# Gated graph layer with normalisation and two-expert routed feed-forward

A Trainium2 kernel in raw Bass, and a series of changes to it. Each change is traced through the code, then its result is given.

The first phase walks `CHUNKS` groups of eight graphs. The tensor engine forms the neighbour products, gates and expert logits, the scalar engine applies scales and sigmoids, the vector engine computes the normalisation factors and finds each token's two experts, and GpSimd scatters finished token rows into the DRAM buffer `rows`. From the routing counts the vector engine then builds a table of row addresses and weight codes. In the second phase the sync engine reads that table and loads rows, weights and biases for `UNITS` tiles of 256 tokens in two passes, one per chosen expert. Order comes from hand-placed semaphores, including the one behind `own`, which counts the vector instructions wrapped in it.

## The inputs

The reference program's inputs, by name, type and shape:

~~~text
x: float32 [128, 128, 128]
adj: float32 [128, 128]
L0_gnn_edge_bias: float32 [128, 128]
L0_gnn_gate_weight: float32 [128, 1]
L0_gnn_bias_gate: float32 [128, 1]
L0_gnn_out_edge_bias: float32 [128, 128]
L0_gnn_out_gate_weight: float32 [128, 1]
L0_gnn_out_bias_gate: float32 [128, 1]
L0_gnn_loop_gate: float32 [128, 1]
L0_ffn_Wg: float32 [128, 8]
L0_ffn_bg: float32 [8]
L0_ffn_W1: float32 [8, 128, 512]
L0_ffn_b1: float32 [8, 512]
L0_ffn_W2: float32 [8, 512, 128]
L0_ffn_b2: float32 [8, 128]
~~~

## The kernel

This version passes the check below. Parts that the changes do not touch are left out, as marked.

~~~python
from contextlib import ExitStack
import concourse.bass as bass
from concourse import mybir
F32 = mybir.dt.float32
F32R = mybir.dt.float32r
BF16 = mybir.dt.bfloat16
I32 = mybir.dt.int32
U32 = mybir.dt.uint32
ALU = mybir.AluOpType
ACT = mybir.ActivationFunctionType
AX_X = mybir.AxisListType.X
P = 128
G = 8
E = 8
EPS = 1e-5
RSQRT_SEED = float(0x5F3759DF)
TILE = 256
BLK = TILE // P
ROW = 2 * P + 4
W_AT, NEXT_AT, TOKEN_AT = 2 * P, 2 * P + 2, 2 * P + 3
PASSES = 2
NREG = PASSES * E
BIG = float(1 << 23)
class Turn:
    def __init__(self, group, step, unroll, total):
        self.group, self.step, self.unroll, self.total = group, step, unroll, total
        self.index = group * unroll + step
    def back(self, n):
        return Turn(self.group, self.step - n, self.unroll, self.total)
    def on(self, n):
        return Turn(self.group, self.step + n, self.unroll, self.total)
    def slot(self, ring):
        assert self.unroll % ring == 0
        return self.step % ring
    @property
    def real(self):
        return not isinstance(self.index, int) or 0 <= self.index < self.total
def wait_turn(eng, sem, each, turn, more):
    value = turn.group * (each * turn.unroll) + (each * turn.step + more)
    if not isinstance(value, int) or value > 0:
        eng.wait_ge(sem, value)
def wait_slot(eng, sems, each, turn, more):
    ring = len(sems)
    s = turn.slot(ring)
    wait_turn(eng, sems[s], each, Turn(turn.group, (turn.step - s) // ring, turn.unroll // ring, 0), more)
class Own:
    def __init__(self, eng, sem):
        self.eng, self.sem, self.n = eng, sem, 0
    def __call__(self, ins):
        ins.then_inc(self.sem, 1)
        self.n += 1
        return self.n
    def sync(self, until=None):
        until = self.n if until is None else until
        if until > 0:
            self.eng.wait_ge(self.sem, until)
def program(nc, x, x_turned, adj, edges, gate_weights, gate_biases, Wg, bg, W1, W2, biases, out):
    N, NB, D = x.shape
    H = W1.shape[2]
    assert N == P and D == P and NB % (4 * G) == 0 and W1.shape[1] == E
    FC = H // P
    CHUNKS = NB // G
    TOKENS = NB * N
    NU = TOKENS // TILE + E - 2
    UNITS = PASSES * NU
    HIGH = (E - 2) * TOKENS
    NROWS = 2 * (E - 1) * TOKENS + 2 * TILE
    UA, UT = 4, 16
    WR, BR, GR, AHEAD = 2, 8, 16, 4
    EARLY = [2 * AHEAD, 3 * AHEAD]
    IN, BACK = 3, 2
    LATE = 1
    PART = CHUNKS - 4
    RING = 5
    assert CHUNKS % UA == 0 and E == 8 and NU <= P and 16 * NROWS < 1 << 24
    LAG = 6
    TURNS = CHUNKS + LAG
    CUT = NU // UT
    LOAD_SPANS = [(1, CUT), (CUT + 1, UNITS // UT)]
    BLANK = NROWS - 2 * TILE
    def unit_at(k):
        return Turn(k // UT, k % UT, UT, UNITS)
    ALL = 48 * (UNITS // 48 + 1)
    def unit(k):
        return Turn(0, k, ALL, UNITS)
    def bank_of_outputs(k):
        return 5 + 2 * (k + BACK) % 3
    def bank_of_rows(k):
        return 5 + (2 * (k - IN) + 1) % 3
    w_dram = nc.dram_tensor("w_split", (E, 2, P, 2 * H), F32).ap()
    rows = nc.dram_tensor("rows", (NROWS, ROW), F32).ap()
    out_rows = out.rearrange("b n d -> (b n) d")
    with ExitStack() as ctx:
        def sb(name, shape, dt=F32):
            return ctx.enter_context(nc.sbuf_tensor(name, list(shape), dt))
        def sem(name):
            return ctx.enter_context(nc.semaphore(name))
        bank = ctx.enter_context(nc.psum_tensor("bank", [P, 8, 512], F32))
# ... lines 99 to 216 left out
        def ps_h(t, half):
            return bank[:, (2 * t.index + half) % 3, :].rearrange("p (c m) -> p c m", m=TILE)
        def ps_y(t):
            return bank[:, 3 + t.slot(2), 0:TILE]
        def ps_o(t):
            return bank[:, bank_of_outputs(t.index), 0:TILE].rearrange("p (j m) -> p j m", j=BLK)
        def ps_x(t):
            return bank[:, bank_of_rows(t.index), 0:TILE]
# ... lines 225 to 294 left out
        N_CONST = 19
        block = ctx.enter_context(nc.Block())
        @block.sync
        def _(sp):
            def load_x(t):
                if t.real:
                    wait_turn(sp, s_x1, 1, t.back(4), 1)
                    b = t.index * G
                    sp.dma_start(xs[:, t.slot(4)], x[:, bass.ds(b, G), :]).then_inc(s_x[t.slot(4)], 16)
                    wait_turn(sp, s_gate, 1, t, -1)
                    sp.dma_start(x_t[:, t.slot(2)], x_turned[:, bass.ds(b, G), :]).then_inc(s_xt_in[t.slot(2)], 16)
            def load_w(k):
                layer, e = k // (E // 2), 2 * (k % (E // 2))
                sp.dma_start(w_raw[k], (W1, W2)[layer][:, e:e + 2, :]).then_inc(s_wl[k], 16)
            def split_at(k):
                layer, e = k // (E // 2), 2 * (k % (E // 2))
                return w_dram[e:e + 2, layer].rearrange("e p h -> p e h")
            def store_hi(k):
                sp.wait_ge(s_whi, k + 1)
                sp.dma_start(split_at(k)[:, :, 0:H], w_hi[k].bitcast(F32)).then_inc(s_ws, 16)
            def store_lo(k):
                sp.wait_ge(s_wlo, k + 1)
                sp.dma_start(split_at(k)[:, :, H:2 * H], w_raw[k]).then_inc(s_wlo_out if k < 4 else s_ws, 16)
            def chunk_of(k):
                return Turn(k // UA, k % UA, UA, CHUNKS)
            def clear(first, until):
                for c in range(first, until):
                    sp.dma_start(rows[c * TOKENS:c * TOKENS + TILE].rearrange("(p j) k -> p j k", j=BLK),
                                 zero.unsqueeze(1).to_broadcast([P, BLK, ROW])).then_inc(s_blank, 16)
            load_x(chunk_of(0))
            sp.dma_start(adj_s[:], adj).then_inc(s_adjin, 16)
# ... lines 326 to 334 left out
            load_x(chunk_of(4))
            for k in range(4):
                store_lo(k)
            load_x(chunk_of(5))
            clear(0, 7)
            load_x(chunk_of(6))
            clear(7, 2 * (E - 1) + 1)
            load_x(chunk_of(7))
            for k in range(4):
                store_hi(k)
            load_x(chunk_of(8))
            for k in range(4, E):
                store_lo(k)
# ... lines 348 to 351 left out
                load_x(chunk_of(k))
            sp.wait_ge(s_ws, 16 * (2 * E - 4))
            sp.wait_ge(s_wlo_out, 16 * 4)
            for k in range(WR):
                for layer, dst in enumerate((w1_t, w2_t)):
                    sp.dma_start(dst[:, k].bitcast(F32).rearrange("p k h -> p (k h)"), w_dram[0, layer]).then_inc(s_pre, 16)
            sp.wait_ge(s_blank, 16 * (2 * (E - 1) + 1))
            sp.wait_ge(s_pre, 16 * 2 * WR)
            sp.wait_ge(s_tab, 1)
            MOST = 16 * BLANK + 2 * E - 1
            def entries(column, first, n, most, least=0):
                _, values = nc.values_load_multi_w_load_instructions(
                    table[column:column + 1, bass.ds(first, n)], engines=[mybir.EngineType.SP], min_val=least, max_val=most,
                    skip_runtime_bounds_check_because="VectorE makes the table's entries from counts that lie in these bounds")
                return values
            def codes(first, n):
                k = int(not isinstance(first, int) or first >= NU)
                return entries(k, first - k * NU, n, MOST)
            def rows_in(t, both):
                if t.real:
                    at = sp.snap(both >> 4, min_val=0, max_val=BLANK + 1)
                    g = t.slot(GR)
                    wait_slot(sp, s_out, 16 * BLK, t, 0)
                    sp.dma_start(got[:, g].rearrange("p j k -> p (j k)"),
                                 rows[bass.ds(at, TILE)].rearrange("(p j) k -> p (j k)", j=BLK)).then_inc(s_got[g], 16)
            def layer_in(t, code_, layer):
                if t.real:
                    held, new = sp.snap(code_ & 8, min_val=0, max_val=8), sp.snap(code_ & 7, min_val=0, max_val=E - 1)
                    k = t.slot(WR)
                    dst, sems = ((w1_t, s_w1), (w2_t, s_w2))[layer]
                    sp.to_reg(new)
                    with sp.If_ne(sp.to_reg(held), 8):
                        if layer == 0:
                            wait_turn(sp, s_mm1, 2, t, 2 - 2 * WR)
                        else:
                            wait_turn(sp, s_mm2, 1, t, 1 - WR)
                        sp.dma_start(dst[:, k].bitcast(F32).rearrange("p k h -> p (k h)"),
                                     w_dram[bass.ds(new, 1), layer].rearrange("a p h -> (a p) h")).then_inc(sems[k], 16)
                    with sp.Else():
                        wait_slot(sp, sems, 16, t, 0)
                        sp.sem_inc(sems[k], 16)
            def biases_in(t, code_):
                if t.real:
                    new = sp.snap(code_ & 7, min_val=0, max_val=E - 1)
                    k = t.slot(BR)
                    wait_turn(sp, s_y, 1, t, 1 - BR)
                    sp.dma_start(b_t[:, k], biases[bass.ds(new, 1)].rearrange("a p k -> (a p) k")).then_inc(s_bt[k], 16)
            def step(t, now, then, rows_too=True):
                if then is not None:
                    layer_in(t.on(1), then, 0)
                    biases_in(t.on(1), then)
                layer_in(t, now, 1)
                if rows_too:
                    rows_in(t.on(AHEAD), now)
            def first_pass(until):
                early = entries(PASSES, 0, AHEAD, MOST)
                least = entries(2 * PASSES + 1, 0, EARLY[0], CHUNKS - PART + 1, 1)
                for i in range(4):
                    sp.wait_ge(s_row[i], 16 * G * PART // 4)
                def ready(k):
                    if k == AHEAD:
                        sp.wait_ge(s_land, 2)
                    sp.wait_ge(s_land, least[k] & 7)
                for k in range(AHEAD):
                    ready(k)
                    rows_in(unit_at(k), early[k])
                now = codes(0, until + 1)
                layer_in(unit_at(0), now[0], 0)
                biases_in(unit_at(0), now[0])
                for k in range(until):
                    step(unit_at(k), now[k], now[k + 1], rows_too=False)
                    if k + AHEAD < EARLY[0]:
                        ready(k + AHEAD)
                    elif k + AHEAD == EARLY[0]:
                        sp.wait_ge(s_land, CHUNKS - PART + 1)
                    rows_in(unit_at(k + AHEAD), now[k])
            def between_passes(first, until):
                now = codes(first, NU - first)
                early = entries(PASSES + 1, 0, AHEAD, MOST)
                needs = entries(2 * PASSES, 0, EARLY[1], NU + 1, 1)
                after = codes(NU, until - NU + 1)
                now = now + after
                for k in range(until - first):
                    step(unit_at(first + k), now[k], now[k + 1], rows_too=False)
                    ahead = first + k + AHEAD - NU
                    if ahead >= 0:
                        if ahead < EARLY[1]:
                            sp.wait_ge(s_landed, needs[ahead] & 127)
                        else:
                            sp.wait_ge(s_landed, NU + 1)
                    rows_in(unit_at(first + k + AHEAD), early[ahead] if 0 <= ahead < AHEAD else now[k])
            def group(g, k):
                now = entries(k, g * UT - k * NU, UT + 1, MOST)
                for i in range(UT):
                    step(Turn(g, i, UT, UNITS), now[i], now[i + 1])
            def written_out(first, until):
                now = codes(first, until - first)
                for k in range(first, until):
                    i = k - first
                    step(unit_at(k), now[i], now[i + 1] if k + 1 < until else None)
            first_pass(LOAD_SPANS[0][0] * UT)
            with sp.Fori(*LOAD_SPANS[0]) as g:
                group(g, 0)
            between_passes(LOAD_SPANS[0][1] * UT, LOAD_SPANS[1][0] * UT)
            with sp.Fori(*LOAD_SPANS[1]) as g:
                group(g, 1)
            written_out(LOAD_SPANS[1][1] * UT, UNITS)
            for i in range(GR):
                sp.wait_ge(s_out[i], 16 * BLK * ((UNITS + GR - 1 - i) // GR))
        @block.gpsimd
        def _(pool):
            own = Own(pool, s_pool)
            pool.memset(ident[:], 0.0).then_inc(s_const, 1)
            pool.memset(ones_b[:], 1.0).then_inc(s_const, 1)
            pool.memset(keep[:], 1.0).then_inc(s_const, 1)
            pool.memset(mean_m[:], 1.0 / D).then_inc(s_const, 1)
            pool.memset(zero, 0.0).then_inc(s_const, 1)
            pool.memset(keep_c[:], 1.0).then_inc(s_const, 1)
            pool.memset(region[:], 0.0).then_inc(s_const, 1)
            pool.memset(code[:], 0.0).then_inc(s_const, 1)
            pool.iota(iota_i[:], pattern=[[1, E]], base=0, channel_multiplier=0).then_inc(s_const, 1)
            pool.iota(node_i[:], pattern=[[0, 1]], base=0, channel_multiplier=1).then_inc(s_const, 1)
            pool.iota(token_of[:], pattern=[[N, NB]], base=0, channel_multiplier=1).then_inc(s_const, 1)
            pool.iota(slot_i[:], pattern=[[1, BLK]], base=0, channel_multiplier=BLK).then_inc(s_const, 1)
            for k in range(PASSES):
                pool.memset(start_f[:, k:k + 1], float(k * HIGH - TOKENS) + 7 / 16).then_inc(s_const, 1)
            pool.wait_ge(s_const, 14)
            pool.affine_select(out=ident[:], in_=ident[:], pattern=[[-1, P]], compare_op=ALU.not_equal,
                               fill=1.0, base=0, channel_multiplier=1).then_inc(s_const, 1)
            pool.affine_select(out=before[:], in_=ones_b[:], pattern=[[1, P]], compare_op=ALU.is_gt,
                               fill=0.0, base=0, channel_multiplier=-1).then_inc(s_const, 1)
            pool.memset(keep[:, :, 0:1], 0.0).then_inc(s_const, 1)
            pool.memset(keep_c[:, :, 0:1], 0.0).then_inc(s_const, 1)
            for e in range(1, E):
# ... lines 486 to 489 left out
            def scatter_rows(t):
                if t.real:
                    wait_turn(pool, s_slot, 1, t, 1)
                    wait_turn(pool, s_rw, 1, t, 1)
                    r = t.index % RING
                    landing = s_row[t.index % 4] if t.index < PART else s_late[t.index - PART]
# ... lines 496 to 499 left out
            def split_lo(k):
                pool.wait_ge(s_whi, k + 1)
                for e in range(2):
                    last = pool.tensor_tensor(w_raw[k][:, e].bitcast(F32R), w_raw[k][:, e], w_hi[k][:, e].bitcast(F32), ALU.subtract)
                last.then_inc(s_wlo, 1)
# ... lines 505 to 514 left out
            def landed(t):
                wait_slot(pool, s_out, 16 * BLK, t, 16 * BLK)
                pool.sem_inc(s_landed, 1)
# ... lines 518 to 534 left out
        def _(act):
# ... lines 536 to 540 left out
            def split_hi(k):
                act.wait_ge(s_wl[k], 16)
                for e in range(2):
                    last = act.activation(w_hi[k][:, e], w_raw[k][:, e], ACT.Copy)
                last.then_inc(s_whi, 1)
# ... lines 546 to 555 left out
            def times_in(t, halves):
                if t.real:
                    wait_turn(act, s_sig, 1, t, 1)
                    for k in halves:
                        wait_turn(act, s_pin, 2, t, k + 1)
                        wait_turn(act, s_oread, 2, t, k - 1)
                        for b in range(4 * k, 4 * k + 4):
                            last = act.activation(t_in[:, b, :], ps_in[:, k, b % 4, :], ACT.Copy, scale=sig[:, t.slot(2), 0, b:b + 1])
                        last.then_inc(s_tin, 1)
            def loop_terms(t, k):
                if t.real:
                    wait_turn(act, s_tout, 2, t, k - 1)
                    for b in range(4 * k, 4 * k + 4):
                        last = act.activation(t_loop[:, b, :], hs[:, t.slot(2), b, :], ACT.Copy, scale=sig[:, t.slot(2), 2, b:b + 1])
                    last.then_inc(s_loop, 1)
            def norm1(t, turn_):
                if t.real:
# ... lines 573 to 575 left out
                    for b in range(G):
                        last = act.activation(hs[:, t.slot(2), b, :], xs[:, t.slot(4), b, :], ACT.Identity,
                                              scale=rstd[:, 0, b:b + 1], bias=shift[:, 0, b:b + 1])
                        if b % 4 == 3:
                            last.then_inc(s_h, 1)
            def norm2(t, turn_):
                if t.real:
                    wait_turn(act, s_norms, 1, turn_, 0)
                    for b in range(G):
                        last = act.activation(row[:, t.index % RING, b, 0:P], row[:, t.index % RING, b, P:2 * P], ACT.Identity,
                                              scale=rstd[:, 1, b:b + 1], bias=shift[:, 1, b:b + 1])
                        if b % 4 == 3:
                            last.then_inc(s_h2, 1)
            def copy_t(t, s_from, s_done_, dst, s_free):
                if t.real:
                    wait_turn(act, s_free, 1, t, 0)
                    for k in range(2):
                        wait_turn(act, s_from, 2, t, k + 1)
                        act.activation(dst[:, 4 * k:4 * k + 4, :], ps_t[:, k], ACT.Copy).then_inc(s_done_, 1)
            def row_weights(t):
                if t.real:
                    wait_turn(act, s_margin, 1, t, 1)
                    act.activation(row[:, t.index % RING, :, W_AT], margin[:], ACT.Sigmoid)
                    act.activation(row[:, t.index % RING, :, W_AT + 1], margin[:], ACT.Sigmoid, scale=-1.0).then_inc(s_rw, 1)
            def turn(t):
                norm1(t.back(1), t)
                gates(t.back(1))
                times_in(t.back(2), [1])
                loop_terms(t.back(2), 0)
                norm2(t.back(4), t)
                loop_terms(t.back(2), 1)
                times_in(t.back(1), [0])
                copy_t(t.back(4), s_h2t_ps, s_h2t, h2T, s_logit)
                row_weights(t.back(5))
                if isinstance(t.index, int) and 1 <= t.index <= 4:
                    for k in range(2 * t.index - 2, 2 * t.index):
                        split_hi(k)
            act.wait_ge(s_const, N_CONST)
            act.activation(warm[:], start_f[:], ACT.Sigmoid)
            act.activation(ident_r[:], ident[:], ACT.Copy).then_inc(s_adj, 1)
            for k in range(TURNS):
                turn(Turn(k // UA, k % UA, UA, CHUNKS))
            act.activation(warm[:], start_f[:], ACT.Gelu)
            def tile_hi(t):
                wait_turn(act, s_xt, 1, t, 1)
                act.activation(in_hi[:, t.slot(IN)], ps_x(t), ACT.Copy).then_inc(s_inhi, 1)
            def gelu(t):
                s, w = t.slot(2), t.slot(BR)
                wait_turn(act, s_hlo, 1, t, -1)
# ... lines 625 to 631 left out
            def copy_y(t):
                w = t.slot(BR)
                wait_turn(act, s_mm2, 1, t, 1)
                wait_turn(act, s_o, 1, t, 1 - BACK)
                act.activation(y_t[:, t.slot(BACK), :], ps_y(t), ACT.Identity, bias=b_t[:, w, FC:FC + 1]).then_inc(s_y, 1)
            units = range(UNITS)
            for k in units[:IN]:
                tile_hi(unit(k))
            for k in units:
                if k - LATE - 1 in units:
                    copy_y(unit(k - LATE - 1))
                gelu(unit(k))
                if k + IN in units:
                    tile_hi(unit(k + IN))
            for k in units[-LATE - 1:]:
                copy_y(unit(k))
        @block.vector
        def _(dve):
            own = Own(dve, s_dve)
            dve.wait_ge(s_const, N_CONST)
            dve.tensor_copy(iota_f[:], iota_i[:]).then_inc(s_iota, 1)
            dve.tensor_copy(node_f[:, 0:1], node_i[:]).then_inc(s_iota, 1)
            dve.tensor_scalar(node_f[:, 1:2], node_i[:], float(AHEAD), None, ALU.add).then_inc(s_iota, 1)
            dve.tensor_scalar(node_f[:, 2:3], node_i[:], -float(WR), None, ALU.add).then_inc(s_iota, 1)
            dve.memset(node_least[:, 0:2], 0.0).then_inc(s_iota, 1)
            dve.tensor_scalar(node_least[:, 2:3], node_i[:], -float(WR), 0.0, ALU.add, ALU.min).then_inc(s_iota, 1)
            dve.tensor_copy(slot_f[:], slot_i[:]).then_inc(s_iota, 1)
            def matrices():
                dve.wait_ge(s_adjc, 1)
                own(dve.scalar_tensor_tensor(out=tmp_m[:, 1, :], in0=adj_s[:], scalar=0.0, in1=adj_s[:], op0=ALU.is_le, op1=ALU.mult))
                own.sync()
                own(dve.scalar_tensor_tensor(out=tmp_m[:, 0, :], in0=adj_t[:], scalar=0.0, in1=adj_t[:], op0=ALU.is_le, op1=ALU.mult))
                own.sync()
                own(dve.scalar_tensor_tensor(out=adj_out[:], in0=adj_s[:], scalar=0.0, in1=tmp_m[:, 1, :], op0=ALU.is_gt, op1=ALU.add))
                own(dve.scalar_tensor_tensor(out=adj_in[:], in0=adj_t[:], scalar=0.0, in1=tmp_m[:, 0, :], op0=ALU.is_gt, op1=ALU.add))
                own.sync()
                own(dve.tensor_tensor(tmp_m[:, 0, :], adj_in[:], adj_t[:], ALU.mult))
                own(dve.tensor_tensor(tmp_m[:, 1, :], adj_out[:], adj_t[:], ALU.mult))
                own.sync()
                dve.tensor_copy(adj_in[:], tmp_m[:, 0, :]).then_inc(s_adj, 1)
                dve.tensor_copy(adj_out[:], tmp_m[:, 1, :]).then_inc(s_adj, 1)
                dve.wait_ge(s_small, 16 * 5)
                for k in range(2):
                    src = eb[:, k, :].unsqueeze(1).to_broadcast([P, 4, P])
                    own(dve.tensor_copy(eb_hi[:, k], src))
                    own.sync()
                    dve.tensor_tensor(eb_lo[:, k], src, eb_hi[:, k].bitcast(F32), ALU.subtract).then_inc(s_adj, 1)
            def centre():
                dve.wait_ge(s_mean, 1)
                dve.tensor_tensor(gate_wc[:], gate_w[:], ps_mean, ALU.subtract).then_inc(s_centred, 1)
            def place_ranks(t):
                if t.real:
                    wait_turn(dve, s_rank, 1, t, 1)
                    dve.tensor_tensor(ranked[:], ps_rank, hot[:, :, 1:G + 1], ALU.mult).then_inc(s_rread, 1)
            def place_rows(t):
                if t.real:
                    dve.tensor_copy(row_i[:, t.index % RING, :, TOKEN_AT], token_of[:, bass.ds(t.index * G, G)])
                    by_pass = ranked[:].rearrange("p (k e) g -> p k g e", e=E)
                    wait_turn(dve, s_rread, 1, t, 1)
                    with nc.allow_low_precision(reason="whole numbers, one of them not zero"):
                        dve.tensor_reduce(slot_low[:, t.index % RING, :], by_pass[:, 0], AX_X, ALU.add)
                        dve.tensor_reduce(row_i[:, t.index % RING, :, NEXT_AT], by_pass[:, 1], AX_X, ALU.add).then_inc(s_slot, 1)
            def turn(t, before_):
                one, mid, two, rt_, pl = t, t.back(2), t.back(3), t.back(5), t.back(LAG)
                norms = one.real or two.real
# ... lines 697 to 699 left out
                def sums(kind, src, b):
                    return dve.bn_stats(stats[:, kind, b:b + 2, :].rearrange("p g k -> p (g k)"),
                                        src[:, b:b + 2].rearrange("p g d -> p d g"))
# ... lines 703 to 740 left out
                def add_loop(k):
                    if mid.real:
                        wait_turn(dve, s_oread, 2, mid, 1 + k)
                        wait_turn(dve, s_loop, 2, mid, 1 + k)
                        half = slice(4 * k, 4 * k + 4)
                        dve.tensor_tensor(t_sum[:, half, :], t_sum[:, half, :], t_loop[:, half, :], ALU.add).then_inc(s_tout, 1)
                def find(b):
                    if rt_.real:
                        return dve.max_index(top_at[:, b, :], top[:, b, :], logit[:, b, :])
# ... lines 750 to 824 left out
                if norms:
# ... lines 826 to 828 left out
                    else:
                        dve.wait_ge(s_h, 2 * CHUNKS)
                    wait_turn(dve, s_h2, 2, two, 0)
                    at = own(dve.scalar_tensor_tensor(out=rstd[:], in0=c, scalar=1.5 * 0.375, in1=y, op0=ALU.add, op1=ALU.mult))
                if rt_.real:
                    if rt_.index == PART:
                        dve.tensor_copy(part[:], count[:, :, G]).then_inc(s_part, 1)
                        dve.wait_ge(s_part, 1)
                    own.sync(hotted)
                    dve.tensor_tensor_scan(count[:].rearrange("p c g -> p (c g)"), keep[:].rearrange("p c g -> p (c g)"),
                                           hot[:].rearrange("p c g -> p (c g)"), 0.0, ALU.mult, ALU.add).then_inc(s_hot, 1)
                times_out(6)
                if norms:
                    own.sync(at)
                    dve.scalar_tensor_tensor(out=shift[:], in0=mean, scalar=-1.0, in1=rstd[:],
                                             op0=ALU.mult, op1=ALU.mult).then_inc(s_norms, 1)
                times_out(7)
                if t.index == 0:
                    centre()
                    matrices()
                if one.real:
                    wait_turn(dve, s_gate, 1, one, 1)
                    wait_turn(dve, s_sig, 1, one, 0)
                    dve.tensor_tensor(gate[:], ps_gate[:, :, 0:3].rearrange("p g k -> p k g"),
                                      rstd[:, 0].unsqueeze(1).to_broadcast([P, 3, G]), ALU.mult).then_inc(s_gnorm, 1)
                until = own.n
                add_loop(1)
                return until
            dve.wait_ge(s_adjt, 1)
            dve.tensor_copy(adj_t[:], ps_t[:, 0, 0, :]).then_inc(s_adjc, 1)
            own(dve.memset(count[:], 0.0))
            own(dve.memset(stats[:], 1.0))
            own.sync()
            until = own.n
            for k in range(TURNS - 1):
                until = turn(Turn(k // UA, k % UA, UA, CHUNKS), until)
            own.sync()
            dve.wait_ge(s_tot, 1)
            dve.wait_ge(s_iota, 7)
            tiles, cnt, upto, base, dcnt = (cls[:, i] for i in range(5))
            own(dve.tensor_scalar(cls_i[:, 0], ps_tot, TILE - 1.0, None, ALU.add))
            own(dve.tensor_copy(cnt, ps_tot))
            own(dve.tensor_copy(part_of[:, 0], ps_part[:, 0]))
            own(dve.tensor_scalar(row_of[:, :, 0], node_f[:], float(TILE), None, ALU.mult))
            own.sync()
            own(dve.tensor_scalar(cls_i[:, 1], cls_i[:, 0], TILE.bit_length() - 1, None, ALU.logical_shift_right))
            own(dve.tensor_copy(dcnt[:, :, 0:1], cnt[:, :, 0:1]))
            own(dve.tensor_tensor(dcnt[:, :, 1:E], cnt[:, :, 1:E], cnt[:, :, 0:E - 1], ALU.subtract))
            own.sync()
            own(dve.tensor_copy(tiles, cls_i[:, 1]))
# ... lines 879 to 881 left out
            own(dve.tensor_tensor_scan(upto.rearrange("p k e -> p (k e)"), keep_c[:].rearrange("p k e -> p (k e)"),
                                       tiles.rearrange("p k e -> p (k e)"), 0.0, ALU.mult, ALU.add))
            own.sync()
            own(dve.tensor_tensor(base, upto, tiles, ALU.subtract))
            own.sync()
            own(dve.tensor_scalar(last_unit[:], upto[:, :, E - 1], -1.0, None, ALU.add))
            own(dve.tensor_scalar(blank_units[:], upto[:, 1, E - 1:E], -1.0, float(NU), ALU.mult, ALU.add))
            own(dve.tensor_scalar(base_row[:], base, float(TILE), None, ALU.mult))
            own.sync()
            own(dve.tensor_scalar(node_to[:, :, 0], node_f[:], last_unit[:, 0:1], None, ALU.min))
            own(dve.tensor_scalar(row_of[:, :, 1], node_f[:], blank_units[:], float(TILE), ALU.subtract, ALU.mult))
            own(dve.tensor_scalar(node_to[:, :, 1], node_f[:], blank_units[:], last_unit[:, 1:2], ALU.subtract, ALU.min))
            own.sync()
            own(dve.tensor_tensor(node_to[:, :, 1], node_to[:, :, 1], node_least[:], ALU.max))
            own(dve.tensor_scalar(blank_seg[:], row_of[:, 0:2, 1], 0.0, BIG, ALU.is_lt, ALU.mult))
            own(dve.tensor_scalar(blank_row[:], row_of[:, 0:2, 1], 0.0, float(BLANK) + 7 / 16, ALU.is_lt, ALU.mult))
            own(dve.tensor_scalar(is_unit[:], row_of[:, 0, 1:2], 0.0, None, ALU.is_ge))
            own.sync()
            for i in range(3):
                own(dve.tensor_tensor(begun[:, i], base, node_to[:, i].unsqueeze(2).to_broadcast([P, PASSES, E]), ALU.is_le))
            own.sync()
            own(dve.tensor_reduce(expert[:], begun[:], AX_X, ALU.add))
            own(dve.tensor_tensor(from_unit[:], begun[:, 0, 1], base[:, 0], ALU.mult))
            own(dve.tensor_tensor(part_of[:, 2], begun[:, 0, 0], part_of[:, 1], ALU.mult))
            for i in range(2):
                own(dve.tensor_tensor(at_unit[:, 0, i], begun[:, i], base_row[:], ALU.mult))
                own(dve.tensor_tensor(at_unit[:, 1, i], begun[:, i], dcnt, ALU.mult))
            own.sync()
            first, rows_of, seg, lim, at, start = (unit_at_[:, i] for i in range(6))
            own(dve.scalar_tensor_tensor(out=change[:], in0=expert[:, 2], scalar=1.0, in1=expert[:, 0], op0=ALU.max, op1=ALU.not_equal))
            own(dve.tensor_reduce(first, at_unit[:, 0], AX_X, ALU.max))
            own(dve.tensor_reduce(rows_of, at_unit[:, 1], AX_X, ALU.add))
            own(dve.tensor_reduce(need[:], from_unit[:], AX_X, ALU.max))
            own(dve.tensor_reduce(of_unit[:, 0:1], part_of[:, 2], AX_X, ALU.add))
            own(dve.scalar_tensor_tensor(out=start, in0=expert[:, 0:2], scalar=float(TOKENS),
                                         in1=start_f[:].unsqueeze(1).to_broadcast([P, 2, PASSES]), op0=ALU.mult, op1=ALU.add))
            own.sync()
            own(dve.tensor_tensor(seg, row_of[:, 0:2], first, ALU.subtract))
            own(dve.tensor_scalar(lim, rows_of, -float(TILE), 0.0, ALU.add, ALU.max))
            own(dve.scalar_tensor_tensor(out=new[:], in0=change[:], scalar=-float(E), in1=expert[:, 0], op0=ALU.mult, op1=ALU.add))
            own(dve.tensor_tensor(start[:, :, 1], start[:, :, 1], blank_row[:], ALU.max))
            own.sync()
            own(dve.scalar_tensor_tensor(out=at, in0=seg, scalar=0.0, in1=lim, op0=ALU.max, op1=ALU.min))
            own(dve.tensor_copy(seg_far[:, 0:1], seg[:, 0, 0:1]))
            own(dve.tensor_tensor(seg_far[:, 1:2], seg[:, 0, 1:2], blank_seg[:, 0:1], ALU.add))
            own.sync()
            own(dve.tensor_tensor(start, start, at, ALU.add))
            own(dve.scalar_tensor_tensor(out=of_unit[:, 1:2], in0=at[:, 0, 0:1], scalar=float(TILE), in1=of_unit[:, 0:1],
                                         op0=ALU.add, op1=ALU.is_gt))
            own(dve.tensor_tensor(ends[:, 0], seg_far[:], at[:, 0], ALU.subtract))
            own(dve.tensor_tensor(ends[:, 1], rows_of[:, 0], at[:, 0], ALU.subtract))
            own.sync()
            dve.scalar_tensor_tensor(out=code[:, 0:PASSES], in0=start[:, 1], scalar=16.0, in1=new[:], op0=ALU.mult, op1=ALU.add).then_inc(s_code, 1)
            dve.tensor_scalar(code[:, PASSES:2 * PASSES], start[:, 0], 16.0, None, ALU.mult).then_inc(s_code, 1)
            dve.tensor_scalar(code[:, 2 * PASSES:2 * PASSES + 1], need[:], is_unit[:], 1.0, ALU.mult, ALU.add).then_inc(s_code, 1)
            dve.tensor_scalar(code[:, 2 * PASSES + 1:2 * PASSES + 2], of_unit[:, 1:2], float(CHUNKS - PART), 1.0,
                              ALU.mult, ALU.add).then_inc(s_code, 1)
            for i in range(2):
                dve.tensor_copy(ends_rep[:, i], ends[:, i].unsqueeze(2).to_broadcast([P, PASSES, P])).then_inc(s_ends, 1)
            dve.wait_ge(s_tab_ps, 1)
            dve.tensor_copy(table[:], ps_table).then_inc(s_tab, 1)
# ... lines 943 to 954 left out
            def tile_lo(t):
                wait_turn(dve, s_inhi, 1, t, 1)
                k = t.slot(IN)
                dve.tensor_tensor(in_lo[:, k], ps_x(t), in_hi[:, k].bitcast(F32), ALU.subtract).then_inc(s_inlo, 1)
            def hidden_hi(t):
                wait_turn(dve, s_mm2, 1, t, -LATE)
                wait_turn(dve, s_act, 2, t, 2)
                dve.tensor_copy(act_hi[:, t.slot(LATE + 1)], act_f[:, t.slot(2)]).then_inc(s_hhi, 1)
            def hidden_lo(t):
                s = t.slot(LATE + 1)
                wait_turn(dve, s_hhi, 1, t, 1)
                dve.tensor_tensor(act_lo[:, s], act_f[:, t.slot(2)], act_hi[:, s].bitcast(F32), ALU.subtract).then_inc(s_hlo, 1)
            def sum_up(t):
                g, second = t.slot(GR), int(t.index >= NU)
# ... lines 969 to 990 left out
        def _(pe):
# ... lines 992 to 995 left out
            def transposed(t, src, s_src, s_dst, bank_free, more):
                for b in range(G):
                    if b % 4 == 0:
                        wait_turn(pe, s_src, 2, t, 1 + b // 4)
                        wait_turn(pe, *bank_free, more + b // 4)
                    last = pe.transpose(ps_t[:, b // 4, b % 4, :], src(b), ident[:])
                    if b % 4 == 3:
                        last.then_inc(s_dst, 1)
            def product(t, k, dst, w, e, s_free, s_dst):
                if t.real:
                    wait_turn(pe, s_h, 2, t, k + 1)
                    if isinstance(t.index, int) and t.index == 0:
                        pe.wait_ge(s_adj, 5)
                    wait_turn(pe, s_free, 2, t, k - 1)
                    pe.matmul(dst[:, k], w[:], hs[:, t.slot(2), 4 * k:4 * k + 4, :], start=True, stop=False)
                    pe.matmul(dst[:, k], ident_r[:], eb_hi[:, e], start=False, stop=False)
                    pe.matmul(dst[:, k], ident_r[:], eb_lo[:, e], start=False, stop=True).then_inc(s_dst, 1)
            def inner(t, k):
                product(t, k, ps_in, adj_in, 0, s_tin, s_pin)
            def outer(t, k):
                product(t, k, ps_out, adj_out, 1, s_oread, s_prod)
            def ranks(t):
                if t.real:
                    pe.wait_ge(s_gnorm, min(t.index + LAG, CHUNKS))
                    wait_turn(pe, s_slot, 1, t, 0)
                    wait_turn(pe, s_hot, 1, t, 1)
                    pe.matmul(ps_rank, before[:], hot[:, :, 1:G + 1], start=True, stop=False)
                    pe.matmul(ps_rank, ones_b[:], region[:], start=False, stop=False)
                    pe.matmul(ps_rank, ones_b[:], count[:, :, 0:G], start=False, stop=True).then_inc(s_rank, 1)
            def gates(t, k):
                if t.real:
                    if k == 0:
# ... lines 1028 to 1030 left out
                        wait_turn(pe, s_gnorm, 1, t, 0)
                        wait_turn(pe, s_rread, 1, t.back(LAG), 1)
                    for b in range(4 * k, 4 * k + 4):
                        last = pe.matmul(ps_gate[:, b, 0:3], x_t[:, t.slot(2), b, :], gate_wc[:], start=True, stop=True)
                    if k == 1:
                        last.then_inc(s_gate, 1)
            def logits(t, k):
                if t.real:
                    wait_turn(pe, s_h2t, 2, t, 1 + k)
                    wait_turn(pe, s_lsum, 1, t, 0)
                    for b in range(4 * k, 4 * k + 4):
                        last = pe.matmul(ps_logit[:, b, :], h2T[:, b, :], wg_s[:], start=True, stop=True)
                    if k == 1:
                        last.then_inc(s_logit, 1)
            def turn(t):
                inner(t.back(2), 1)
                ranks(t.back(LAG))
                logits(t.back(5), 0)
                outer(t.back(2), 1)
                logits(t.back(5), 1)
                inner(t.back(1), 0)
                gates(t, 0)
                outer(t.back(1), 0)
                gates(t, 1)
                two = t.back(4)
                if two.real:
                    transposed(two, lambda b: row[:, two.index % RING, b, 0:P], s_h2, s_h2t_ps, (s_h2t, 2, two), -1)
            pe.wait_ge(s_small, 16 * 5)
            pe.matmul(ps_mean, mean_m[:], gate_w[:], start=True, stop=True).then_inc(s_mean, 1)
            for k in range(TURNS):
                turn(Turn(k // UA, k % UA, UA, CHUNKS))
            pe.wait_ge(s_lsum, CHUNKS)
            pe.matmul(ps_tot.rearrange("p k e -> p (k e)"), ones_b[:], count[:, :, G], start=True, stop=True)
            pe.wait_ge(s_part, 1)
            pe.matmul(ps_part.rearrange("p k e -> p (k e)"), ones_b[:], part[:], start=True, stop=True).then_inc(s_tot, 1)
            pe.wait_ge(s_code, 4)
            pe.wait_ge(s_tout, 2 * CHUNKS)
            pe.transpose(ps_table, code[:], ident[:]).then_inc(s_tab_ps, 1)
            pe.wait_ge(s_ends, 2)
            for i in range(2):
# ... lines 1071 to 1073 left out
            def unit_turned(t):
                g = t.slot(GR)
                wait_slot(pe, s_got, 16, t, 16)
                wait_turn(pe, s_done, 1, t, -IN - BACK)
                for j in range(BLK):
                    last = pe.transpose(ps_x(t)[:, j * P:(j + 1) * P], got[:, g, j, 0:P], ident[:])
                last.then_inc(s_xt, 1)
# ... lines 1081 to 1108 left out
            def unit_back(t):
                wait_turn(pe, s_y, 1, t, 1)
                if t.index + BACK + 1 < UNITS:
                    wait_turn(pe, s_inlo, 1, t.on(BACK + 1), 1)
                else:
                    wait_turn(pe, s_done, 1, t, -2)
                for j in range(BLK):
                    last = pe.transpose(ps_o(t)[:, j, :], y_t[:, t.slot(BACK), j * P:(j + 1) * P], ident[:])
                last.then_inc(s_o, 1)
# ... lines 1118 to 1135 left out
def laid_out(x, adj, L0_gnn_edge_bias, L0_gnn_gate_weight, L0_gnn_bias_gate, L0_gnn_out_edge_bias, L0_gnn_out_gate_weight,
# ... lines 1137 to 1139 left out
    E_, D, H = W1.shape
# ... lines 1141 to 1154 left out
def kernel(**inputs):
# ... lines 1156 to 1161 left out
    for name, a in laid_out(**inputs).items():
        a = _np.ascontiguousarray(a)
        arrays[f"in_{name}_dram"] = a
        args.append(nc.dram_tensor(f"in_{name}_dram", a.shape, _mybir.dt.from_np(a.dtype), kind="ExternalInput").ap())
    shape = inputs["x"].shape
    args.append(nc.dram_tensor("out_0_dram", shape, _mybir.dt.float32, kind="ExternalOutput").ap())
# ... lines 1168 to 1171 left out
~~~

## The check

Each version is built for the chip and then run in the instruction-level simulator with its race detector on. The run must end, and the outputs must be finite and agree with the reference within bounds. A version can fail by a data race (a PSUM bank conflict among them), a semaphore race, a deadlock, NaN or inf, wrong values, a read of memory that it has not written, or a refusal by the build. The simulator fills memory that was never written with NaN and refuses most reads of bytes that still belong to an earlier tile.

## Change 1, to the kernel above

~~~diff
--- before.py
+++ after.py
@@ -916,24 +916,22 @@
             own(dve.scalar_tensor_tensor(out=start, in0=expert[:, 0:2], scalar=float(TOKENS),
                                          in1=start_f[:].unsqueeze(1).to_broadcast([P, 2, PASSES]), op0=ALU.mult, op1=ALU.add))
             own.sync()
-            own(dve.tensor_tensor(seg, row_of[:, 0:2], first, ALU.subtract))
+            own(dve.scalar_tensor_tensor(out=new[:], in0=change[:], scalar=-float(E), in1=expert[:, 0], op0=ALU.mult, op1=ALU.add))
+            for i in range(2):
+                own(dve.tensor_scalar(seg[:, i], first[:, i], node_f[:, i:i + 1], -float(TILE), ALU.subtract, ALU.mult))
             own(dve.tensor_scalar(lim, rows_of, -float(TILE), 0.0, ALU.add, ALU.max))
-            own(dve.scalar_tensor_tensor(out=new[:], in0=change[:], scalar=-float(E), in1=expert[:, 0], op0=ALU.mult, op1=ALU.add))
-            own(dve.tensor_tensor(start[:, :, 1], start[:, :, 1], blank_row[:], ALU.max))
-            own.sync()
-            own(dve.scalar_tensor_tensor(out=at, in0=seg, scalar=0.0, in1=lim, op0=ALU.max, op1=ALU.min))
-            own(dve.tensor_copy(seg_far[:, 0:1], seg[:, 0, 0:1]))
-            own(dve.tensor_tensor(seg_far[:, 1:2], seg[:, 0, 1:2], blank_seg[:, 0:1], ALU.add))
+            own.sync()
+            own(dve.tensor_tensor(at, seg, lim, ALU.min))
             own.sync()
             own(dve.tensor_tensor(start, start, at, ALU.add))
             own(dve.scalar_tensor_tensor(out=of_unit[:, 1:2], in0=at[:, 0, 0:1], scalar=float(TILE), in1=of_unit[:, 0:1],
                                          op0=ALU.add, op1=ALU.is_gt))
-            own(dve.tensor_tensor(ends[:, 0], seg_far[:], at[:, 0], ALU.subtract))
+            own(dve.tensor_tensor(ends[:, 0], seg[:, 0], at[:, 0], ALU.subtract))
             own(dve.tensor_tensor(ends[:, 1], rows_of[:, 0], at[:, 0], ALU.subtract))
             own.sync()
             dve.scalar_tensor_tensor(out=code[:, 0:PASSES], in0=start[:, 1], scalar=16.0, in1=new[:], op0=ALU.mult, op1=ALU.add).then_inc(s_code, 1)
             dve.tensor_scalar(code[:, PASSES:2 * PASSES], start[:, 0], 16.0, None, ALU.mult).then_inc(s_code, 1)
-            dve.tensor_scalar(code[:, 2 * PASSES:2 * PASSES + 1], need[:], is_unit[:], 1.0, ALU.mult, ALU.add).then_inc(s_code, 1)
+            dve.tensor_scalar(code[:, 2 * PASSES:2 * PASSES + 1], need[:], 1.0, None, ALU.add).then_inc(s_code, 1)
             dve.tensor_scalar(code[:, 2 * PASSES + 1:2 * PASSES + 2], of_unit[:, 1:2], float(CHUNKS - PART), 1.0,
                               ALU.mult, ALU.add).then_inc(s_code, 1)
             for i in range(2):
~~~

The change computes `seg` from `first` and `node_f`, and drops the floor at zero, `seg_far`, `blank_row` and `is_unit` from the table's arithmetic. Two things are to be checked: whether `first` is counted in the unit in which `node_f` is subtracted from it, and whether `start`, `ends` and the `need` column are right for second-pass units numbered below `blank_units`.

`at_unit[:, 0, i]` is still `begun[:, i]` times `base_row`, and `base_row` is `base` times `TILE`, so `first` counts rows. `node_f` counts units. The new `seg` is therefore 256 times (`node_f` minus `first`), a difference of units and rows. Let the first pass hold units of classes 0 and 1, class 1 beginning at unit b ≥ 1. For that unit `first` is 256b and `seg` is 256(b − 256b) = −65280b.

`at` is now the plain minimum of `seg` and `lim`, so it stays negative. Before `at` is added, `start` is 2 × `TOKENS` − `TOKENS` + 7/16, giving row `TOKENS` − 65280b. The assert `NU <= P` limits `TOKENS` to 122 × 256 = 31232, so the row is below zero. The runtime bounds check is skipped, and `rows_in` reads `rows[bass.ds(at, TILE)]` outside `rows`.

Second-pass units below `blank_units` are wrong too: `seg` no longer subtracts `blank_units`, `blank_row` no longer reaches `start`, `ends` loses `blank_seg`, and `need` loses `is_unit`. First-pass loads come earlier in the sync engine's program, so the negative row is met first.

Verdict: it reads memory that it has not written, or goes out of bounds.

Result: the version read memory that it had not written, or went out of bounds.

~~~text
OOBError: RegAP byte_offset=3497312256 out of bounds for memref rows with byte size max_offset=239083520
~~~

## Change 2, to the kernel above

~~~diff
--- before.py
+++ after.py
@@ -83,6 +83,8 @@
     ALL = 48 * (UNITS // 48 + 1)
     def unit(k):
         return Turn(0, k, ALL, UNITS)
+    def chunk(k):
+        return Turn(k // UA, k % UA, UA, CHUNKS)
     def bank_of_outputs(k):
         return 5 + 2 * (k + BACK) % 3
     def bank_of_rows(k):
@@ -613,8 +615,15 @@
             act.wait_ge(s_const, N_CONST)
             act.activation(warm[:], start_f[:], ACT.Sigmoid)
             act.activation(ident_r[:], ident[:], ACT.Copy).then_inc(s_adj, 1)
-            for k in range(TURNS):
-                turn(Turn(k // UA, k % UA, UA, CHUNKS))
+            for k in range(CHUNKS + 2):
+                turn(chunk(k))
+            norm2(chunk(CHUNKS - 2), chunk(CHUNKS + 2))
+            copy_t(chunk(CHUNKS - 2), s_h2t_ps, s_h2t, h2T, s_logit)
+            norm2(chunk(CHUNKS - 1), chunk(CHUNKS + 3))
+            row_weights(chunk(CHUNKS - 3))
+            copy_t(chunk(CHUNKS - 1), s_h2t_ps, s_h2t, h2T, s_logit)
+            row_weights(chunk(CHUNKS - 2))
+            row_weights(chunk(CHUNKS - 1))
             act.activation(warm[:], start_f[:], ACT.Gelu)
             def tile_hi(t):
                 wait_turn(act, s_xt, 1, t, 1)
@@ -1057,8 +1066,22 @@
                     transposed(two, lambda b: row[:, two.index % RING, b, 0:P], s_h2, s_h2t_ps, (s_h2t, 2, two), -1)
             pe.wait_ge(s_small, 16 * 5)
             pe.matmul(ps_mean, mean_m[:], gate_w[:], start=True, stop=True).then_inc(s_mean, 1)
-            for k in range(TURNS):
-                turn(Turn(k // UA, k % UA, UA, CHUNKS))
+            for k in range(CHUNKS + 2):
+                turn(chunk(k))
+            def turned_rows(t):
+                transposed(t, lambda b: row[:, t.index % RING, b, 0:P], s_h2, s_h2t_ps, (s_h2t, 2, t), -1)
+            for k in range(2):
+                logits(chunk(CHUNKS - 3), k)
+            ranks(chunk(CHUNKS - 4))
+            turned_rows(chunk(CHUNKS - 2))
+            for k in range(2):
+                logits(chunk(CHUNKS - 2), k)
+            turned_rows(chunk(CHUNKS - 1))
+            ranks(chunk(CHUNKS - 3))
+            for k in range(2):
+                logits(chunk(CHUNKS - 1), k)
+            ranks(chunk(CHUNKS - 2))
+            ranks(chunk(CHUNKS - 1))
             pe.wait_ge(s_lsum, CHUNKS)
             pe.matmul(ps_tot.rearrange("p k e -> p (k e)"), ones_b[:], count[:, :, G], start=True, stop=True)
             pe.wait_ge(s_part, 1)
~~~

The change ends the scalar and tensor engines' loops after `CHUNKS + 2` turns and writes out the remaining calls in a new order. Two things are to be checked: whether `norm2(chunk(CHUNKS - 1), chunk(CHUNKS + 3))` can have its `s_norms` count before `row_weights(chunk(CHUNKS - 3))` runs, and whether the reordered `ranks`, `logits` and `turned_rows` calls meet no circular wait with the vector engine's turns.

Write C for `CHUNKS`. The vector engine's `turn` raises `s_norms` at `shift` while `one` or `two = t.back(3)` is real, so turns 0 to C+2 raise it C+3 times. `norm2(chunk(CHUNKS - 1), chunk(CHUNKS + 3))` waits for C+3. The last raise needs `s_h2` at 2(C−1), which `norm2` of C−2 supplies ahead on the scalar queue. `row_weights(chunk(CHUNKS - 3))` frees `margin` for chunk C−2, which becomes `rt_` only in turn C+3. The count thus arrives first, and the swapped calls write different slots of the five in `row`.

On the tensor engine, `logits` of C−3 and `ranks` of C−4 need turn C+1 and serve turn C+2. `logits` of C−2, `turned_rows` of C−1 and `ranks` of C−3 need `s_lsum` C−2, `s_norms` C+3 and `s_hot` C−2, all from turn C+2. `logits` of C−1 and `ranks` of C−2 need turn C+3, and `ranks` of C−1 needs turn C+4. Each turn's own `logits` and `ranks` stand earlier in the list, so no circle closes.

Verdict: it passes the check.

Result: the version passed the check.

## Change 3, on top of change 2

~~~diff
--- before.py
+++ after.py
@@ -869,8 +869,84 @@
             own(dve.memset(stats[:], 1.0))
             own.sync()
             until = own.n
-            for k in range(TURNS - 1):
-                until = turn(Turn(k // UA, k % UA, UA, CHUNKS), until)
+            for k in range(CHUNKS + 2):
+                until = turn(chunk(k), until)
+            def last_sums(t):
+                own.sync(until)
+                dve.wait_ge(s_norms, CHUNKS + 2)
+                left = t.index - RING
+                dve.wait_ge(s_row[left % 4], 16 * G * (left // 4 + 1))
+                wait_turn(dve, s_tout, 2, t, 2)
+                x1 = row[:, t.index % RING, :, P:2 * P]
+                dve.scalar_tensor_tensor(out=x1, in0=t_sum[:], scalar=0.0, in1=xs[:, t.slot(4)], op0=ALU.max, op1=ALU.add).then_inc(s_x1, 1)
+                wait_turn(dve, s_x1, 1, t, 1)
+                for b in range(0, G, 2):
+                    own(dve.bn_stats(stats[:, 1, b:b + 2, :].rearrange("p g k -> p (g k)"), x1[:, b:b + 2].rearrange("p g d -> p d g")))
+            def last_norms(t):
+                var, a, c, w, y = (ln_tmp[:, i, 1] for i in range(5))
+                now = ln_bits[:, 1, 1].bitcast(F32)
+                own.sync()
+                own(dve.tensor_scalar(var, stats[:, 1, :, 2], 1.0 / D, EPS, ALU.mult, ALU.add))
+                own.sync()
+                own(dve.tensor_scalar(ln_bits[:, 0, 1], var.bitcast(I32), 1, None, ALU.logical_shift_right))
+                own.sync()
+                own(dve.tensor_scalar(ln_bits[:, 1, 1], ln_bits[:, 0, 1], -1.0, RSQRT_SEED, ALU.mult, ALU.add))
+                own.sync()
+                own(dve.tensor_tensor(a, now, now, ALU.mult))
+                own.sync()
+                own(dve.tensor_tensor(w, a, var, ALU.mult))
+                own.sync()
+                own(dve.scalar_tensor_tensor(out=c, in0=w, scalar=-10.0 / 3.0, in1=w, op0=ALU.add, op1=ALU.mult))
+                own.sync()
+                own(dve.scalar_tensor_tensor(out=y, in0=c, scalar=5.0, in1=now, op0=ALU.add, op1=ALU.mult))
+                own.sync()
+                own(dve.tensor_tensor(a, y, y, ALU.mult))
+                own.sync()
+                own(dve.scalar_tensor_tensor(out=c, in0=a, scalar=-0.5 * 0.375 ** 3, in1=var, op0=ALU.mult, op1=ALU.mult))
+                own.sync()
+                wait_turn(dve, s_h2, 2, t, 0)
+                own(dve.scalar_tensor_tensor(out=rstd[:, 1], in0=c, scalar=1.5 * 0.375, in1=y, op0=ALU.add, op1=ALU.mult))
+                own.sync()
+                dve.scalar_tensor_tensor(out=shift[:, 1], in0=stats[:, 1, :, 1], scalar=-1.0, in1=rstd[:, 1],
+                                         op0=ALU.mult, op1=ALU.mult).then_inc(s_norms, 1)
+            def last_two(t):
+                wait_turn(dve, s_logit, 1, t, 1)
+                dve.tensor_tensor(logit[:], ps_logit, bg_s[:].unsqueeze(1).to_broadcast([P, G, E]), ALU.add).then_inc(s_lsum, 1)
+                wait_turn(dve, s_lsum, 1, t, 1)
+                for b in range(G):
+                    own(dve.max(top[:, b, :], logit[:, b, :]))
+                own.sync()
+                dve.tensor_tensor(rt[:, 2, :], top[:, :, 0], top[:, :, 1], ALU.subtract)
+                for b in range(G):
+                    own(dve.max_index(top_at[:, b, :], top[:, b, :], logit[:, b, :]))
+                own.sync()
+                i0, i1 = top_at[:, :, 0], top_at[:, :, 1]
+                own(dve.tensor_tensor(pair[:, 0, :], i0, i1, ALU.min))
+                own(dve.tensor_tensor(pair[:, 1, :], i0, i1, ALU.max))
+                own(dve.tensor_tensor(rt[:, 0, :], i0, i1, ALU.is_lt))
+                own.sync()
+                own(dve.tensor_scalar(rt[:, 1, :], rt[:, 0, :], 2.0, -1.0, ALU.mult, ALU.add))
+            def last_counts(t):
+                wait_turn(dve, s_rread, 1, t, 0)
+                dve.tensor_copy(hot[:, :, 0:1], count[:, :, G:G + 1])
+                own(dve.tensor_tensor(hot[:, :, 1:G + 1].rearrange("p (k e) g -> p k e g", e=E),
+                                      iota_f[:].unsqueeze(1).unsqueeze(3).to_broadcast([P, PASSES, E, G]),
+                                      pair[:].unsqueeze(2).to_broadcast([P, PASSES, E, G]), ALU.is_equal))
+                wait_turn(dve, s_rw, 1, t, 0)
+                dve.tensor_tensor(margin[:], rt[:, 2, :], rt[:, 1, :], ALU.mult).then_inc(s_margin, 1)
+                own.sync()
+                dve.tensor_tensor_scan(count[:].rearrange("p c g -> p (c g)"), keep[:].rearrange("p c g -> p (c g)"),
+                                       hot[:].rearrange("p c g -> p (c g)"), 0.0, ALU.mult, ALU.add).then_inc(s_hot, 1)
+            last_sums(chunk(CHUNKS - 1))
+            last_norms(chunk(CHUNKS - 1))
+            place_ranks(chunk(CHUNKS - 4))
+            place_rows(chunk(CHUNKS - 4))
+            for k in range(CHUNKS - 3, CHUNKS):
+                last_two(chunk(k))
+                if k > CHUNKS - 3:
+                    place_ranks(chunk(k - 1))
+                    place_rows(chunk(k - 1))
+                last_counts(chunk(k))
             own.sync()
             dve.wait_ge(s_tot, 1)
             dve.wait_ge(s_iota, 7)
~~~

The change ends the vector engine's loop after `CHUNKS + 2` turns and writes its remaining work as `last_sums`, `last_norms`, `last_two` and `last_counts`. Two things are to be checked: whether the waits in `last_sums` and `last_norms` protect `row`, `rstd` and `shift` until their earlier readers finish, and whether `rt[:, 1, :]` is complete before the multiply into `margin` reads it.

`last_sums` has `left` = `CHUNKS - 6`, the chunk that last held the same one of the `RING` = 5 slots of `row`. It waits on `s_row[left % 4]` for `16 * G` per chunk, so that scatter has landed before `x1` is written. `last_norms` waits for `s_h2` at 2(`CHUNKS` − 1), which means both halves of `norm2` for `CHUNKS - 2` have read `rstd[:, 1]` and `shift[:, 1]`. These buffers are protected.

`last_two` ends with the counted write of `rt[:, 1, :]`; call its count n. The `own.sync()` before it asked for n − 1. For chunk `CHUNKS - 3`, `last_counts` follows directly. Its wait on `s_rread` is met by `place_ranks(chunk(CHUNKS - 4))`, issued before `last_two`, and its wait on `s_rw` by `row_weights` of `CHUNKS - 4`. Neither implies n, and the next `own.sync()` stands after the multiply into `margin`. That multiply reads `rt[:, 1, :]` unordered with its write.

The Trainium skill's VectorE page says one intervening vector op removes the measured stale read; two writes of `hot` intervene, so the broken rule is the race detector's.

Verdict: it fails with a data race.

Result: the version failed with a data race.

~~~text
RaceCondition: Single-core race (core 0)
READ(rt) without proper synchronization with prior op WRITE(rt) which is DVE instruction #965, but this READ is only synchronized with DVE instructions through #964.
Prior Instruction I-10277 : DVE TensorScalarPtr wait:S[dve_own]>=306 out=[dt.float32@rt_set+8:[[24, 128], [1, 8]]] in=[dt.float32@rt_set:[[24, 128], [1, 8]], 2, -1] op0=AluOpType.mult reverse0=False op1=AluOpType.add reverse1=False apply_transpose=False is_tensor_scalar_addr=False is_scalar_tensor_tensor=False is_tensor_tensor_scan=False negate_second_output=False  update:S[dve_own]++1
Current Instruction I-10282 : DVE TensorTensor wait:S[row_weights_ready]>=13 out=[dt.float32@margin_set:[[8, 128], [1, 8]]] in=[dt.float32@rt_set+16:[[24, 128], [1, 8]], dt.float32@rt_set+8:[[24, 128], [1, 8]]] op=AluOpType.mult  update:S[margins_ready]++1
~~~

## Change 4, on top of change 2

~~~diff
--- before.py
+++ after.py
@@ -869,8 +869,86 @@
             own(dve.memset(stats[:], 1.0))
             own.sync()
             until = own.n
-            for k in range(TURNS - 1):
-                until = turn(Turn(k // UA, k % UA, UA, CHUNKS), until)
+            for k in range(CHUNKS + 2):
+                until = turn(chunk(k), until)
+            def last_sums(t):
+                own.sync(until)
+                dve.wait_ge(s_norms, CHUNKS + 2)
+                left = t.index - RING
+                dve.wait_ge(s_row[left % 4], 16 * G * (left // 4 + 1))
+                wait_turn(dve, s_tout, 2, t, 2)
+                x1 = row[:, t.index % RING, :, P:2 * P]
+                dve.scalar_tensor_tensor(out=x1, in0=t_sum[:], scalar=0.0, in1=xs[:, t.slot(4)], op0=ALU.max, op1=ALU.add).then_inc(s_x1, 1)
+                wait_turn(dve, s_x1, 1, t, 1)
+                for b in range(0, G, 2):
+                    own(dve.bn_stats(stats[:, 1, b:b + 2, :].rearrange("p g k -> p (g k)"), x1[:, b:b + 2].rearrange("p g d -> p d g")))
+            def last_norms(t):
+                var, a, c, w, y = (ln_tmp[:, i, 1] for i in range(5))
+                now = ln_bits[:, 1, 1].bitcast(F32)
+                own.sync()
+                own(dve.tensor_scalar(var, stats[:, 1, :, 2], 1.0 / D, EPS, ALU.mult, ALU.add))
+                own.sync()
+                own(dve.tensor_scalar(ln_bits[:, 0, 1], var.bitcast(I32), 1, None, ALU.logical_shift_right))
+                own.sync()
+                own(dve.tensor_scalar(ln_bits[:, 1, 1], ln_bits[:, 0, 1], -1.0, RSQRT_SEED, ALU.mult, ALU.add))
+                own.sync()
+                own(dve.tensor_tensor(a, now, now, ALU.mult))
+                own.sync()
+                own(dve.tensor_tensor(w, a, var, ALU.mult))
+                own.sync()
+                own(dve.scalar_tensor_tensor(out=c, in0=w, scalar=-10.0 / 3.0, in1=w, op0=ALU.add, op1=ALU.mult))
+                own.sync()
+                own(dve.scalar_tensor_tensor(out=y, in0=c, scalar=5.0, in1=now, op0=ALU.add, op1=ALU.mult))
+                own.sync()
+                own(dve.tensor_tensor(a, y, y, ALU.mult))
+                own.sync()
+                own(dve.scalar_tensor_tensor(out=c, in0=a, scalar=-0.5 * 0.375 ** 3, in1=var, op0=ALU.mult, op1=ALU.mult))
+                own.sync()
+                wait_turn(dve, s_h2, 2, t, 0)
+                own(dve.scalar_tensor_tensor(out=rstd[:, 1], in0=c, scalar=1.5 * 0.375, in1=y, op0=ALU.add, op1=ALU.mult))
+                own.sync()
+                dve.scalar_tensor_tensor(out=shift[:, 1], in0=stats[:, 1, :, 1], scalar=-1.0, in1=rstd[:, 1],
+                                         op0=ALU.mult, op1=ALU.mult).then_inc(s_norms, 1)
+            def last_two(t):
+                wait_turn(dve, s_logit, 1, t, 1)
+                dve.tensor_tensor(logit[:], ps_logit, bg_s[:].unsqueeze(1).to_broadcast([P, G, E]), ALU.add).then_inc(s_lsum, 1)
+                wait_turn(dve, s_lsum, 1, t, 1)
+                for b in range(G):
+                    own(dve.max(top[:, b, :], logit[:, b, :]))
+                own.sync()
+                dve.tensor_tensor(rt[:, 2, :], top[:, :, 0], top[:, :, 1], ALU.subtract)
+                for b in range(G):
+                    own(dve.max_index(top_at[:, b, :], top[:, b, :], logit[:, b, :]))
+                own.sync()
+                i0, i1 = top_at[:, :, 0], top_at[:, :, 1]
+                own(dve.tensor_tensor(pair[:, 0, :], i0, i1, ALU.min))
+                own(dve.tensor_tensor(pair[:, 1, :], i0, i1, ALU.max))
+                own(dve.tensor_tensor(rt[:, 0, :], i0, i1, ALU.is_lt))
+                own.sync()
+                own(dve.tensor_scalar(rt[:, 1, :], rt[:, 0, :], 2.0, -1.0, ALU.mult, ALU.add))
+            def last_counts(t):
+                signed = own.n
+                wait_turn(dve, s_rread, 1, t, 0)
+                dve.tensor_copy(hot[:, :, 0:1], count[:, :, G:G + 1])
+                own(dve.tensor_tensor(hot[:, :, 1:G + 1].rearrange("p (k e) g -> p k e g", e=E),
+                                      iota_f[:].unsqueeze(1).unsqueeze(3).to_broadcast([P, PASSES, E, G]),
+                                      pair[:].unsqueeze(2).to_broadcast([P, PASSES, E, G]), ALU.is_equal))
+                wait_turn(dve, s_rw, 1, t, 0)
+                own.sync(signed)
+                dve.tensor_tensor(margin[:], rt[:, 2, :], rt[:, 1, :], ALU.mult).then_inc(s_margin, 1)
+                own.sync()
+                dve.tensor_tensor_scan(count[:].rearrange("p c g -> p (c g)"), keep[:].rearrange("p c g -> p (c g)"),
+                                       hot[:].rearrange("p c g -> p (c g)"), 0.0, ALU.mult, ALU.add).then_inc(s_hot, 1)
+            last_sums(chunk(CHUNKS - 1))
+            last_norms(chunk(CHUNKS - 1))
+            place_ranks(chunk(CHUNKS - 4))
+            place_rows(chunk(CHUNKS - 4))
+            for k in range(CHUNKS - 3, CHUNKS):
+                last_two(chunk(k))
+                if k > CHUNKS - 3:
+                    place_ranks(chunk(k - 1))
+                    place_rows(chunk(k - 1))
+                last_counts(chunk(k))
             own.sync()
             dve.wait_ge(s_tot, 1)
             dve.wait_ge(s_iota, 7)
~~~

The change gives the vector engine a written-out tail after `CHUNKS + 2` turns, in which `last_counts` waits on `own.sync(signed)` before computing `margin`. Two things are to be checked: whether the count saved in `signed` covers every write of `rt` that the multiply reads, and whether the calls from `last_sums` to `last_counts` raise each semaphore in an order the scalar and tensor engines can follow.

`last_two` ends with the counted write of `rt[:, 1, :]`. `place_ranks` and `place_rows` call no `own`, so `signed = own.n` is that write's count for all three chunks, and `own.sync(signed)` stands directly before the multiply. The other operand, `rt[:, 2, :]`, is written ahead of eight counted `max_index` instructions, which the next `own.sync()` awaits; the Trainium skill's PSUM page calls the vector queue strict FIFO. Both operands are covered.

Write C for `CHUNKS`. `last_sums` waits for `s_norms` and `s_tout` counts that turn C+1 raised, and for the scatter of C−6, whose rows were placed in turn C. Of the other engines' work `last_norms` needs only `norm2` of C−2, and it raises `s_norms` to C+3, releasing `norm2` and `turned_rows` of C−1. `place_ranks` of C−4 takes `ranks` of C−4, fed by turn C+1. `last_two` and `last_counts` of C−3 raise `s_lsum`, `s_margin` and `s_hot` to C−2, which release `logits` of C−2, `row_weights` of C−3 and `ranks` of C−3. The pair for C−2 then finds `s_logit` C−1, `s_rank` C−2 and `s_rw` C−2, and raises its three counts to C−1 for the last chunk. Each wait meets an earlier raise, so no circle closes.

Verdict: it passes the check.

Result: the version passed the check.
